# A change to a kernel

A Trainium2 kernel in Tile for eight cores. Each change is traced through the code before it is run; then its result is given, and at the end why.

## The inputs

From the reference program:

~~~python
kernel_name = 'mk_adj_resnorm_d4_adj_r2_622e81'
~~~

The reference program's inputs, by name, type and shape, before any split over the cores:

~~~text
x: bfloat16 [2048, 256]
adj: bfloat16 [2048, 2048]
L0_gnn_W_stack: bfloat16 [2, 256, 512]
L1_gnn_W: bfloat16 [256, 256]
L2_gnn_W_neigh: bfloat16 [256, 256]
L2_gnn_b_neigh: bfloat16 [256]
L2_gnn_W_self: bfloat16 [256, 256]
L2_gnn_b_self: bfloat16 [256]
L3_gnn_W1: bfloat16 [256, 128]
L3_gnn_b1: bfloat16 [128]
L3_gnn_W2: bfloat16 [128, 256]
L3_gnn_b2: bfloat16 [256]
~~~

## The kernel

This version passes the check below.

~~~python
from concourse import mybir, bass
BF = mybir.dt.bfloat16
F32 = mybir.dt.float32
AF = mybir.ActivationFunctionType
ALU = mybir.AluOpType
AX = mybir.AxisListType
ET = mybir.EngineType
def input_shard_spec():
    return {"adj": (("core_a", "core_b", "hbm"), None)}
def kernel(tc, ins, outs):
    nc = tc.nc
    out = outs[0]
    V, A, G, PE, SP = nc.vector, nc.scalar, nc.gpsimd, nc.tensor, nc.sync
    with tc.sbuf_pool(name="sb", bufs=1) as sb, tc.psum_pool(name="ps", bufs=1) as ps, \
            tc.manual_schedule(engines={ET.PE, ET.Activation, ET.DVE, ET.Pool}):
        uid = [0]
        def S(shape, dt=BF, name="s"):
            uid[0] += 1
            return sb.tile([128] + list(shape), dt, name=f"{name}{uid[0]}")
        def B(bank, shape, dt=F32, name="p"):
            uid[0] += 1
            return ps.tile([128] + list(shape), dt, name=f"{name}{uid[0]}", offset=bank * 2048)
        def mm(o, l, r, start, stop, skip=False):
            PE.matmul(o, l, r, start=start, stop=stop, skip_group_check=skip)
        x, adj = ins["x"], ins["adj"]
        W0 = S([2, 512], name="W0")
        W0n = S([2, 512], name="W1g")
        xr = [S([4, 256], name="xr") for _ in range(4)]
        xo = S([2, 256], name="xo")
        ad = [S([2048], name="ad") for _ in range(2)]
        wst = ins["L0_gnn_W_stack"].rearrange("l (t p) e -> p l t e", p=128)
        xv = x.rearrange("(t p) d -> p t d", p=128)
        pid = A.partition_id()
        A.dma_start(out=xo[:], in_=x[bass.ds(pid * 256, 256), :].rearrange("(t p) d -> p t d", p=128))
        SP.dma_start(out=W0[:], in_=wst[:, 0])
        for c in range(4):
            SP.dma_start(out=xr[c][:], in_=xv[:, c * 4:(c + 1) * 4])
        for it in range(2):
            SP.dma_start(out=ad[it][:], in_=adj[it * 128:(it + 1) * 128, :])
        SP.dma_start(out=W0n[:], in_=wst[:, 1])
        wnm = {}
        for k, n in (("L1_gnn_W", 256), ("L2_gnn_W_neigh", 256), ("L2_gnn_W_self", 256), ("L3_gnn_W1", 128)):
            wnm[k] = S([2, n], name="w")
            SP.dma_start(out=wnm[k][:], in_=ins[k].rearrange("(t p) e -> p t e", p=128))
        wnm["L3_gnn_W2"] = S([256], name="w")
        SP.dma_start(out=wnm["L3_gnn_W2"][:], in_=ins["L3_gnn_W2"][:, :])
        brow = {}
        for k, n in (("L2_gnn_b_neigh", 256), ("L2_gnn_b_self", 256), ("L3_gnn_b1", 128), ("L3_gnn_b2", 256)):
            brow[k] = sb.tile([1, n], BF, name="b" + k)
            SP.dma_start(out=brow[k][:], in_=ins[k].rearrange("(o n) -> o n", o=1))
        ones = S([512], name="ones")
        V.memset(ones[:], 1.0)
        ident = S([128], name="ident")
        from concourse.masks import make_identity
        make_identity(nc, ident[:])
        mean = S([128], name="mean")
        V.memset(mean[:], 1.0 / 256)
        epsc = S([1], F32, name="eps")
        V.memset(epsc[:], 1e-5)
        A.preload_act_table_set("natural_log_exp_and_others")
        KG = [S([8, 256], name="KG") for _ in range(2)]
        VG = [S([8, 256], name="VG") for _ in range(2)]
        H1G = [S([8, 256], name="H1G") for _ in range(2)]
        H2G = [S([8, 256], name="H2G") for _ in range(2)]
        TG = [S([8, 128], name="TG") for _ in range(2)]
        HG = [S([8, 128], name="HG") for _ in range(2)]
        YG = [S([8, 256], name="YG") for _ in range(2)]
        allb = [b[:] for g in (KG, VG, H1G, H2G, TG, HG, YG) for b in g]
        with tc.collective(replica_groups=[list(range(8))], shared_outs=allb, sems=14) as cc:
            semi = [0]
            def bcast(dst, src):
                s = cc.sems[semi[0]]
                semi[0] += 1
                inc = cc.remote_dma_broadcast_einops(dst[:], src, remote_sem=s, repeat="R p f -> S p R f")
                return lambda: cc.wait_inc(s, inc, acquire=[dst[:]])
            def tr(o, i):
                PE.transpose(o, i, ident[:])
            def warm(n, bank, rhs=None, cols=512):
                w = B(bank, [512], F32, name="warm")
                for _ in range(n):
                    mm(w[:, 0:cols], ones[:, 0:128], ones[:, 0:cols] if rhs is None else rhs, True, True)
            vc = V.tensor_copy
            ac = A.copy
            def trW(W, *banks):
                ps_ = []
                for w in range(2):
                    pt = B(banks[w], [2, 2, 128], BF)
                    for et in range(2):
                        for dt in range(2):
                            tr(pt[:, et, dt, :], W[:, dt, w * 256 + et * 128: w * 256 + (et + 1) * 128])
                    ps_.append(pt)
                return ps_
            def mmM(WT, bank):
                pm = B(bank, [2, 256], F32)
                for dt in range(2):
                    for et in range(2):
                        mm(pm[:, dt, :], WT[:, 0, et, dt * 128:(dt + 1) * 128], WT[:, 1, et, :], et == 0, et == 1)
                return pm
            xT = S([2, 2048], name="xT")
            def xTtr(c, bank):
                pt = B(bank, [2, 4, 128], BF)
                for t in range(4):
                    for dt in range(2):
                        tr(pt[:, dt, t, :], xr[c][:, t, dt * 128:(dt + 1) * 128])
                return pt
            def xTev(c, pt, ev):
                ev(xT[:, :, c * 512:(c + 1) * 512], pt[:].rearrange("p d t i -> p d (t i)"))
            warm(5, 7)
            pw = trW(W0, 0, 1)
            WT0 = S([2, 2, 256], name="WT")
            vc(WT0[:, 0], pw[0][:].rearrange("p e t d -> p e (t d)"))
            ac(WT0[:, 1], pw[1][:].rearrange("p e t d -> p e (t d)"))
            px = xTtr(0, 2)
            xTev(0, px, vc)
            pm = mmM(WT0, 4)
            M0 = S([2, 256], name="M")
            ac(M0[:], pm[:])
            pt = B(3, [2, 2, 128], BF)
            for dt in range(2):
                for it in range(2):
                    tr(pt[:, dt, it, :], xo[:, it, dt * 128:(dt + 1) * 128])
            xoT = S([2, 256], name="xoT")
            vc(xoT[:], pt[:].rearrange("p d t i -> p d (t i)"))
            px1 = xTtr(1, 5)
            xTev(1, px1, ac)
            px = xTtr(2, 2)
            xTev(2, px, vc)
            QT = [S([2, 128], name="QT") for _ in range(2)]
            pqs = []
            for it in range(2):
                pq = B(6 + it, [2, 128], F32)
                for d2 in range(2):
                    for dt in range(2):
                        mm(pq[:, d2, :], M0[:, dt, d2 * 128:(d2 + 1) * 128], xoT[:, dt, it * 128:(it + 1) * 128], dt == 0, dt == 1)
                pqs.append(pq)
            vc(QT[0][:], pqs[0][:])
            ac(QT[1][:], pqs[1][:])
            px = xTtr(3, 3)
            xTev(3, px, vc)
            st = {}
            def scores(l, it, h, QTt, keys, bank):
                sp = B(bank, [1024], F32, name="S")
                for b in range(2):
                    for dt in range(2):
                        mm(sp[:, b * 512:(b + 1) * 512], QTt[:, dt, :], keys(h, b, dt), dt == 0, dt == 1)
                st[l, it, h] = sp
            def smax(l, it, h, k, pieces=1):
                nmx = st[l, it, "nmx"]
                n = 1024 // pieces
                for q in range(pieces):
                    V.tensor_reduce(nmx[:, k + q:k + q + 1], st[l, it, h][:, q * n:(q + 1) * n], axis=AX.X, op=ALU.max, negate=True)
            def snm(l, it, n):
                nm = S([1], F32, name="nm")
                if n == 2:
                    nmx = st[l, it, "nmx"]
                    V.tensor_tensor(nm[:], nmx[:, 0:1], nmx[:, 1:2], op=ALU.min)
                else:
                    V.tensor_reduce(nm[:], st[l, it, "nmx"][:, 0:n], axis=AX.X, op=ALU.min)
                return nm
            def sexp(l, it, h, nm):
                P = S([1024], name="P")
                s = S([1], F32, name="rs")
                A.activation(P[:], st[l, it, h][:], AF.Exp, bias=nm, accum_out=s[:])
                st[l, it, h, "P"], st[l, it, h, "s"] = P, s
            def ptr(l, it, h, bank):
                pt = B(bank, [8, 128], BF, name="pt")
                for q in range(8):
                    tr(pt[:, q, :], st[l, it, h, "P"][:, q * 128:(q + 1) * 128])
                st[l, it, h, "p"] = pt
            adT = S([16, 256], name="adT")
            adR = adT[:].rearrange("p (r t) i -> p t r i", t=2)
            def pmask(l, it, h):
                T = S([8, 128], name="PT")
                if l == 0:
                    m = adT[:, h * 8:h * 8 + 8, it * 128:(it + 1) * 128]
                else:
                    m = adR[:, h, :, it * 128:(it + 1) * 128]
                V.tensor_tensor(T[:], st[l, it, h, "p"][:], m, op=ALU.mult)
                st[l, it, h, "T"] = T
            def adtr(it, h, bank):
                pt = B(bank, [8, 128], BF)
                for t in range(8):
                    tr(pt[:, t, :], ad[it][:, (h * 8 + t) * 128:(h * 8 + t + 1) * 128])
                return pt
            def adev(it, h, pt, ev):
                ev(adT[:, h * 8:(h + 1) * 8, it * 128:(it + 1) * 128], pt[:])
            k0 = lambda h, b, dt: xT[:, dt, h * 1024 + b * 512: h * 1024 + (b + 1) * 512]
            for l in range(2):
                for it in range(2):
                    st[l, it, "nmx"] = S([4], F32, name="nmx")
            scores(0, 0, 0, QT[0], k0, 0)
            smax(0, 0, 0, 0)
            p0 = adtr(0, 0, 6)
            adev(0, 0, p0, ac)
            scores(0, 0, 1, QT[0], k0, 2)
            p1 = adtr(0, 1, 7)
            adev(0, 1, p1, ac)
            smax(0, 0, 1, 1)
            nm0 = snm(0, 0, 2)
            scores(0, 1, 0, QT[1], k0, 4)
            smax(0, 1, 0, 0)
            sexp(0, 0, 0, nm0[:])
            sexp(0, 0, 1, nm0[:])
            scores(0, 1, 1, QT[1], k0, 6)
            smax(0, 1, 1, 1)
            nm1 = snm(0, 1, 2)
            def av0(it, hs, yT, bs=range(8)):
                for h in hs:
                    for b in bs:
                        t = h * 8 + b
                        for dt in range(2):
                            mm(yT[:, dt, :], xr[t // 4][:, t % 4, dt * 128:(dt + 1) * 128], st[0, it, h, "T"][:, b, :],
                               (h, b, dt) == (0, 0, 0), (h, b) == (1, 7), skip=True)
            def rinv0(it):
                s = S([1], F32, name="st")
                V.tensor_tensor(s[:], st[0, it, 0, "s"][:], st[0, it, 1, "s"][:], op=ALU.add)
                r = S([1], F32, name="ri")
                V.reciprocal(r[:], s[:])
                return r
            def wh0(it, yT, bank, ev):
                ys = S([2, 128], name="yTs")
                ev(ys[:], yT[:])
                o = B(bank, [256], F32, name="o0")
                for dt in range(2):
                    mm(o[:], ys[:, dt, :], W0[:, dt, 0:256], dt == 0, dt == 1)
                return o
            xp, xpT, Vt, QT1 = [None] * 2, [None] * 2, [None] * 2, [None] * 2
            wK, wV = [None] * 2, [None] * 2
            def lk0(it, o, r):
                v = S([256], F32, name="v")
                V.scalar_tensor_tensor(v[:], o[:], r[:], xo[:, it, :], op0=ALU.mult, op1=ALU.add)
                xb = S([256], name="xb")
                V.scalar_tensor_tensor(xb[:], v[:], 0.01, v[:], op0=ALU.mult, op1=ALU.max)
                return v, xb
            def xbtr(xb, bank):
                pt = B(bank, [2, 128], BF)
                for dt in range(2):
                    tr(pt[:, dt, :], xb[:, dt * 128:(dt + 1) * 128])
                return pt
            def epi0(it, pt, ev):
                xpT[it] = S([2, 128], name="xpT")
                ev(xpT[it][:], pt[:])
                wK[it] = bcast(KG[it], xpT[it][:].rearrange("p a b -> p (a b)"))
            pvs = [None] * 2
            def pv0(it, bank):
                pvs[it] = B(bank, [256], F32, name="pv")
                for dt in range(2):
                    mm(pvs[it][:], xpT[it][:, dt, :], W0n[:, dt, 0:256], dt == 0, dt == 1)
            def sendv(it):
                Vt[it] = S([256], name="Vt")
                ac(Vt[it][:], pvs[it][:])
                wV[it] = bcast(VG[it], Vt[it][:])
            def xp_(it, vv):
                xp[it] = S([256], F32, name="xp")
                V.scalar_tensor_tensor(xp[it][:], vv[:], 0.01, vv[:], op0=ALU.mult, op1=ALU.max)
            KGv = [KG[h][:].rearrange("p r (a c) -> p a r c", a=2) for h in range(2)]
            k1 = lambda h, b, dt: KGv[h][:, dt, b * 4:(b + 1) * 4, :]
            def q1(it, bank, ev):
                pq = B(bank, [2, 128], F32)
                for d2 in range(2):
                    for dt in range(2):
                        mm(pq[:, d2, :], M1[:, dt, d2 * 128:(d2 + 1) * 128], xpT[it][:, dt, :], dt == 0, dt == 1)
                QT1[it] = S([2, 128], name="QT1")
                ev(QT1[it][:], pq[:])
            ptr(0, 0, 0, 0)
            p0 = adtr(1, 0, 1)
            ptr(0, 0, 1, 2)
            p1 = adtr(1, 1, 3)
            pmask(0, 0, 0)
            pmask(0, 0, 1)
            adev(1, 0, p0, vc)
            sexp(0, 1, 0, nm1[:])
            sexp(0, 1, 1, nm1[:])
            adev(1, 1, p1, ac)
            yT0 = B(0, [2, 128], F32, name="yT")
            av0(0, [0], yT0)
            ptr(0, 1, 0, 4)
            pmask(0, 1, 0)
            r0 = rinv0(0)
            av0(0, [1], yT0)
            ptr(0, 1, 1, 6)
            pw = trW(W0n, 1, 3)
            WT1 = S([2, 2, 256], name="WT")
            for w in range(2):
                ac(WT1[:, w], pw[w][:].rearrange("p e t d -> p e (t d)"))
            o0 = wh0(0, yT0, 2, vc)
            yT1 = B(5, [2, 128], F32, name="yT")
            av0(1, [0], yT1)
            pmask(0, 1, 1)
            v0, xb0 = lk0(0, o0, r0)
            r1 = rinv0(1)
            av0(1, [1], yT1, range(4))
            pt = xbtr(xb0, 0)
            av0(1, [1], yT1, range(4, 8))
            epi0(0, pt, vc)
            pm = mmM(WT1, 3)
            M1 = S([2, 256], name="M")
            ac(M1[:], pm[:])
            o1 = wh0(1, yT1, 7, vc)
            pdeg = B(6, [2], F32, name="pdeg")
            def degmm(it):
                for t in range(16):
                    mm(pdeg[:, it:it + 1], adT[:, t, it * 128:(it + 1) * 128], ones[:, 0:1], t == 0, t == 15)
            degmm(0)
            v1, xb1 = lk0(1, o1, r1)
            q1(0, 1, ac)
            pt = xbtr(xb1, 4)
            degmm(1)
            epi0(1, pt, vc)
            dg = S([2], F32, name="dg")
            vc(dg[:], pdeg[:])
            xp_(0, v0)
            W1c = S([2, 256], name="W1c")
            WTc = S([2, 512], name="WTc")
            W3c = S([2, 128], name="W3c")
            def center(dst, src, n, b0):
                p = B(b0, [n], F32, name="cm")
                for dt in range(2):
                    mm(p[:], mean[:], src(dt), dt == 0, dt == 1)
                c = S([n], F32, name="cms")
                ac(c[:], p[:])
                for dt in range(2):
                    G.tensor_tensor(dst[:, dt, :], src(dt), c[:], op=ALU.subtract)
            def av1(it, h, bank, bs=range(8)):
                if bs[0] == 0:
                    st[1, it, h, "o"] = B(bank, [256], F32, name="o1")
                o = st[1, it, h, "o"]
                for b in bs:
                    mm(o[:], st[1, it, h, "T"][:, b, :], VG[h][:, b, :], b == 0, b == 7)
            nms = [None] * 2
            def m1b(it):
                smax(1, it, 1, 1)
                nms[it] = snm(1, it, 2)
            def e1b(it):
                e1x(it)
                e1f(it)
            def e1x(it):
                sexp(1, it, 1, nms[it][:])
            def e1f(it):
                f = S([1], F32, name="f")
                A.activation(f[:], st[1, it, "nmx"][:, 0:1], AF.Exp, bias=nms[it][:], scale=-1.0)
                st[1, it, "f"] = f
            wK[0]()
            scores(1, 0, 0, QT1[0], k1, 0)
            smax(1, 0, 0, 0)
            xp_(1, v1)
            q1(1, 5, ac)
            pv0(0, 3)
            sendv(0)
            scores(1, 1, 0, QT1[1], k1, 4)
            ld = S([2], F32, name="ld")
            A.activation(ld[:], dg[:], AF.Ln, bias=1.0)
            ldp = S([2], F32, name="ldp")
            A.activation(ldp[:], dg[:], AF.Ln, bias=epsc[:])
            lnd = S([2], F32, name="lnd")
            G.tensor_scalar(lnd[:], ld[:], -0.5, None, op0=ALU.mult)
            lnu = S([2], F32, name="lnu")
            G.tensor_scalar(lnu[:], ld[:], 0.5, None, op0=ALU.mult)
            epsd = S([2], F32, name="epsd")
            G.tensor_scalar(epsd[:], dg[:], 1e-5, 1e-5, op0=ALU.mult, op1=ALU.add)
            rd = S([2], F32, name="rd")
            G.tensor_scalar(rd[:], dg[:], 1e-5, None, op0=ALU.add)
            epsp = S([2], F32, name="epsp")
            G.tensor_tensor(epsp[:], rd[:], rd[:], op=ALU.mult)
            G.tensor_scalar(epsp[:], epsp[:], 1e-5, None, op0=ALU.mult)
            sexp(1, 0, 0, st[1, 0, "nmx"][:, 0:1])
            smax(1, 1, 0, 0)
            wK[1]()
            scores(1, 0, 1, QT1[0], k1, 2)
            pv0(1, 6)
            sendv(1)
            sexp(1, 1, 0, st[1, 1, "nmx"][:, 0:1])
            ptr(1, 0, 0, 0)
            scores(1, 1, 1, QT1[1], k1, 6)
            m1b(0)
            e1b(0)
            pmask(1, 0, 0)
            ptr(1, 1, 0, 4)
            center(W1c, lambda dt: wnm["L1_gnn_W"][:, dt, :], 256, 5)
            m1b(1)
            e1b(1)
            wV[0]()
            av1(0, 0, 1)
            pmask(1, 1, 0)
            ptr(1, 0, 1, 2)
            pmask(1, 0, 1)
            av1(1, 0, 5, range(4))
            sm = {}
            def sm_s(it):
                s = S([1], F32, name="st")
                V.scalar_tensor_tensor(s[:], st[1, it, 0, "s"][:], st[1, it, "f"][:], st[1, it, 1, "s"][:], op0=ALU.mult, op1=ALU.add)
                sm[it] = s
            def sm_r(it):
                r = S([1], F32, name="ri")
                V.reciprocal(r[:], sm[it][:])
                st[1, it, "r"] = r
            def sm_f(it):
                q = S([1], F32, name="fr")
                V.tensor_tensor(q[:], st[1, it, "r"][:], st[1, it, "f"][:], op=ALU.mult)
                st[1, it, "fr"] = q
            def sm_t(it):
                t1 = S([256], F32, name="t1")
                V.scalar_tensor_tensor(t1[:], st[1, it, 0, "o"][:], st[1, it, "fr"][:], xp[it][:], op0=ALU.mult, op1=ALU.add)
                st[1, it, "t1"] = t1
            def g_v(it):
                v = S([256], F32, name="v")
                V.scalar_tensor_tensor(v[:], st[1, it, 1, "o"][:], st[1, it, "r"][:], st[1, it, "t1"][:], op0=ALU.mult, op1=ALU.add)
                return v
            def g_l(v):
                l = S([256], F32, name="l")
                V.scalar_tensor_tensor(l[:], v[:], 0.01, v[:], op0=ALU.mult, op1=ALU.max)
                return l
            def g_yb(it, l):
                yb = S([256], name="yb")
                V.tensor_tensor(yb[:], l[:], xo[:, it, :], op=ALU.add)
                return yb
            def gat1_y(it, l):
                y = S([256], F32, name="y")
                V.tensor_tensor(y[:], l[:], xo[:, it, :], op=ALU.add)
                return y
            def ln_stats(y):
                s6 = S([6], F32, name="s6")
                V.bn_stats(s6[:], y[:])
                mv = S([2], F32, name="mv")
                V.bn_aggr(mv[:], s6[:])
                return mv
            def lnL(mv, bias):
                L = S([1], F32, name="L")
                A.activation(L[:], mv[:, 1:2], AF.Ln, bias=bias)
                return L
            def rs_of(L, bias=None):
                r = S([1], F32, name="rstd")
                if bias is None:
                    A.activation(r[:], L[:], AF.Exp, scale=-0.5)
                else:
                    A.activation(r[:], L[:], AF.Exp, scale=-0.5, bias=bias)
                return r
            def norm(o, y, mv, r, eng):
                eng.tensor_scalar(o, y[:], mv[:, 0:1], r[:], op0=ALU.subtract, op1=ALU.mult)
            def ytr(yb, bank, ev):
                pt = B(bank, [2, 128], BF)
                for dt in range(2):
                    tr(pt[:, dt, :], yb[:, dt * 128:(dt + 1) * 128])
                yT = S([2, 128], name="yT")
                ev(yT[:], pt[:])
                return yT
            def ymm(yT, W, n, bank):
                p = B(bank, [n], F32, name="u")
                for dt in range(2):
                    mm(p[:], yT[:, dt, :], W[:, dt, :], dt == 0, dt == 1)
                return p
            def scl(p, r, n=256):
                u = S([n], name="u")
                A.activation(u[:], p[:, 0:n], AF.Copy, scale=r[:])
                return u
            sm_s(0)
            ptr(1, 1, 1, 6)
            sm_s(1)
            sm_r(0)
            sm_r(1)
            sm_f(0)
            sm_f(1)
            sm_t(0)
            wV[1]()
            av1(0, 1, 3)
            pmask(1, 1, 1)
            av1(1, 0, 5, range(4, 8))
            v0 = g_v(0)
            av1(1, 1, 7)
            sm_t(1)
            l0 = g_l(v0)
            yb0 = g_yb(0, l0)
            mv0 = ln_stats(yb0)
            v1 = g_v(1)
            pw2 = B(4, [2, 2, 256], BF)
            for w, k in enumerate(("L2_gnn_W_neigh", "L2_gnn_W_self")):
                for ft in range(2):
                    for gt in range(2):
                        tr(pw2[:, ft, w, gt * 128:(gt + 1) * 128], wnm[k][:, gt, ft * 128:(ft + 1) * 128])
            h1s, u1, w1 = [None] * 2, [None] * 2, [None] * 2
            l1 = g_l(v1)
            yT_ = ytr(yb0, 0, ac)
            warm(2, 2)
            L = lnL(mv0, epsc[:])
            r_ = rs_of(L, lnd[:, 0:1])
            pu = ymm(yT_, W1c, 256, 1)
            u1[0] = scl(pu, r_)
            w1[0] = bcast(H1G[0], u1[0][:])
            yb1 = g_yb(1, l1)
            mv1 = ln_stats(yb1)
            warm(3, 2)
            WT2 = S([2, 512], name="WT2")
            vc(WT2[:], pw2[:].rearrange("p f w g -> p f (w g)"))
            yT_ = ytr(yb1, 0, ac)
            warm(2, 2)
            L1_ = lnL(mv1, epsc[:])
            r_ = rs_of(L1_, lnd[:, 1:2])
            pu = ymm(yT_, W1c, 256, 5)
            u1[1] = scl(pu, r_)
            w1[1] = bcast(H1G[1], u1[1][:])
            ru0 = rs_of(L, lnu[:, 0:1])
            ru1 = rs_of(L1_, lnu[:, 1:2])
            for it, (l_, mv_, ru_) in enumerate(((l0, mv0, ru0), (l1, mv1, ru1))):
                y = gat1_y(it, l_)
                h1s[it] = S([256], F32, name="h1s")
                norm(h1s[it][:], y, mv_, ru_, G)
            def ident_mm(o, r):
                mm(o[:], ident[:], r[:], False, False)
            def prop(o, GB, it, h, rs, first, last):
                for R in rs:
                    mm(o[:], adT[:, 2 * R + h, it * 128:(it + 1) * 128], GB[h][:, R, :],
                       first and R == 0, last and R == 7)
            warm(3, 4)
            bbd = [S([256], F32, name="bbd") for _ in range(2)]
            o = [B(2 + 4 * it, [256], F32, name="z") for it in range(2)]
            def more_weights():
                center(W3c, lambda dt: wnm["L3_gnn_W1"][:, dt, :], 128, 3)
                center(WTc, lambda dt: WT2[:, dt, :], 512, 7)
                pb = B(5, [256], F32, name="pb")
                mm(pb[:], ones[0:1, 0:128], brow["L2_gnn_b_neigh"][:], True, False)
                mm(pb[:], ones[0:1, 0:128], brow["L2_gnn_b_self"][:], False, True)
                bb = S([256], F32, name="bb")
                ac(bb[:], pb[:])
                for it in range(2):
                    G.tensor_scalar(bbd[it][:], bb[:], rd[:, it:it + 1], None, op0=ALU.mult)
                return bb
            def layer(o, GB, w, own, resid, eps, nxt, W, n, ebias, fill=None):
                w[0]()
                prop(o[0], GB, 0, 0, range(8), True, False)
                prop(o[1], GB, 1, 0, range(4), True, False)
                if fill:
                    fill()
                ident_mm(o[0], own[0])
                w[1]()
                prop(o[0], GB, 0, 1, range(8), False, True)
                prop(o[1], GB, 1, 0, range(4, 8), False, False)
                ident_mm(o[1], own[1])
                prop(o[1], GB, 1, 1, range(2), False, False)
                ybs, yTs, mvs, pus, rs, us, ws, Ls = ([None] * 2 for _ in range(8))
                def relu_y(it):
                    ybs[it] = S([256], name="yb")
                    V.scalar_tensor_tensor(ybs[it][:], o[it][:], 0.0, resid[it][:], op0=ALU.max, op1=ALU.add)
                    mvs[it] = ln_stats(ybs[it])
                def send(it):
                    Ls[it] = lnL(mvs[it], eps(it))
                    rs[it] = rs_of(Ls[it])
                    pus[it] = ymm(yTs[it], W[:, :, 0:min(n, 256)], min(n, 256), 1 + 4 * it)
                    us[it] = scl(pus[it], rs[it], min(n, 256))
                    ws[it] = bcast(nxt[it], us[it][:])
                relu_y(0)
                yTs[0] = ytr(ybs[0], 0, ac)
                prop(o[1], GB, 1, 1, range(2, 8), False, True)
                relu_y(1)
                send(0)
                yTs[1] = ytr(ybs[1], 4, ac)
                send(1)
                rr = [rs_of(Ls[it], ebias(it)) for it in range(2)] if ebias else rs
                if n > 256:
                    pus = [ymm(yTs[it], W[:, :, 256:n], n - 256, 4 * it) for it in range(2)]
                def residual(dt=F32):
                    res = []
                    for it in range(2):
                        y = S([256], F32, name="y")
                        V.scalar_tensor_tensor(y[:], o[it][:], 0.0, resid[it][:], op0=ALU.max, op1=ALU.add)
                        res.append(S([256], dt, name="res"))
                        norm(res[it][:], y, mvs[it], rr[it], G)
                    return res
                return ws, pus, rr, residual
            w2, pus, rr, h2f = layer(o, H1G, w1, u1, h1s, lambda it: epsd[:, it:it + 1], H2G, WTc, 512, lambda it: ldp[:, it:it + 1], more_weights)
            warm(4, 1)
            hs = [S([256], name="hs") for _ in range(2)]
            for it in range(2):
                V.scalar_tensor_tensor(hs[it][:], pus[it][:], rr[it][:], bbd[it][:], op0=ALU.mult, op1=ALU.add)
            h2p = h2f()
            o_ = o
            o = [B(3 + 4 * it, [256], F32, name="z") for it in range(2)]
            wt, pus, rr, h3f = layer(o, H2G, w2, hs, h2p, lambda it: epsp[:, it:it + 1], TG, W3c, 128, None)
            h3 = h3f(BF)
            wh = [None, None]
            warm(2, 0)
            p = [B(2 + 4 * it, [128], F32, name="hid") for it in range(2)]
            for it in range(2):
                mm(p[it][:], ones[0:1, 0:128], brow["L3_gnn_b1"][:], True, False)
            for h in range(2):
                wt[h]()
                for it in range(2):
                    for R in range(8):
                        mm(p[it][:], adT[:, 2 * R + h, it * 128:(it + 1) * 128], TG[h][:, R, :], False, h == 1 and R == 7)
            for it in range(2):
                hid = S([128], name="hid")
                A.activation(hid[:], p[it][:], AF.Relu)
                wh[it] = bcast(HG[it], hid[:])
            z = [B(3 + 4 * it, [128], F32, name="zh") for it in range(2)]
            o = [B(4 * it, [256], F32, name="o4") for it in range(2)]
            for it in range(2):
                mm(o[it][:], ones[0:1, 0:128], brow["L3_gnn_b2"][:], True, False)
                mm(o[it][:], ident[:], h3[it][:], False, False)
            for it in range(2):
                for h in range(2):
                    if it == 0:
                        wh[h]()
                    for R in range(8):
                        mm(z[it][:], HG[h][:, R, :], adT[:, 2 * R + h, it * 128:(it + 1) * 128], h == 0 and R == 0, h == 1 and R == 7)
            wy = [None, None]
            zs = [S([128], name="zs") for _ in range(2)]
            for it in range(2):
                ac(zs[it][:], z[it][:])
                mm(o[it][:], zs[it][:], wnm["L3_gnn_W2"][:], False, True)
            s6 = [S([6], F32, name="s6") for _ in range(2)]
            mvs = [S([2], F32, name="mv") for _ in range(2)]
            for it in range(2):
                V.bn_stats(s6[it][:], o[it][:])
            for it in range(2):
                V.bn_aggr(mvs[it][:], s6[it][:])
            rs = [rs_of(lnL(mvs[it], epsc[:])) for it in range(2)]
            for it in range(2):
                yb = S([256], name="yb")
                norm(yb[:], o[it], mvs[it], rs[it], V)
                wy[it] = bcast(YG[it], yb[:])
            ov = out.rearrange("(r t p) d -> p t r d", t=2, p=128)
            for it in range(2):
                wy[it]()
                SP.dma_start(out=ov[:, it], in_=YG[it][:])
~~~

## The check

Each version is built for the chip and then run in the instruction-level simulator with its race detector on. The run must end, and the outputs must be finite and agree with the reference within bounds. A version can fail by a data race, a semaphore race, a deadlock, NaN or inf, wrong values, a read of memory that it has not written, or a refusal by the build. The simulator fills memory that was never written with NaN and refuses most reads of bytes that still belong to an earlier tile. Tile gives a tile its slot at its first write; tiles of one tag take their slots in the order in which the code first writes them, while other ready work may be reordered; a deadlock over slots is found when the kernel is built. The race detector takes semaphore waits and drains, with what follows from them, as order. Queue order serves between TensorE's matmuls and transposes, except in the row-tile case below; on another engine it does not order a compute instruction's write after an earlier compute instruction's read, whatever the distance. It also counts as data races, when nothing orders them, two engines on one PSUM bank and 32-partition quadrant, reads included; two matmuls from different row tiles of one tiling mode into one bank and quadrant; and two Pool instructions in which different Q7 cores both read or both write the same 16 partitions, the cores being counted from each operand's start partition. A wait on an engine's compute instruction covers its earlier compute instructions. Most reads of SBUF or PSUM bytes last written under another tensor's name are refused, padding included.

## Change 1, to the kernel above

~~~diff
--- before.py
+++ after.py
@@ -32,9 +32,17 @@
         xv = x.rearrange("(t p) d -> p t d", p=128)
         pid = A.partition_id()
         A.dma_start(out=xo[:], in_=x[bass.ds(pid * 256, 256), :].rearrange("(t p) d -> p t d", p=128))
-        SP.dma_start(out=W0[:], in_=wst[:, 0])
+        for w in range(2):
+            SP.dma_start(out=W0[:, :, w * 256:(w + 1) * 256], in_=wst[:, 0, :, w * 256:(w + 1) * 256])
+        brow = {}
+        for k, n in (("L2_gnn_b_neigh", 256), ("L2_gnn_b_self", 256), ("L3_gnn_b1", 128), ("L3_gnn_b2", 256)):
+            brow[k] = sb.tile([1, n], BF, name="b" + k)
+        load_b = lambda k: SP.dma_start(out=brow[k][:], in_=ins[k].rearrange("(o n) -> o n", o=1))
         for c in range(4):
             SP.dma_start(out=xr[c][:], in_=xv[:, c * 4:(c + 1) * 4])
+            if c == 0:
+                load_b("L2_gnn_b_neigh")
+                load_b("L2_gnn_b_self")
         for it in range(2):
             SP.dma_start(out=ad[it][:], in_=adj[it * 128:(it + 1) * 128, :])
         SP.dma_start(out=W0n[:], in_=wst[:, 1])
@@ -44,10 +52,8 @@
             SP.dma_start(out=wnm[k][:], in_=ins[k].rearrange("(t p) e -> p t e", p=128))
         wnm["L3_gnn_W2"] = S([256], name="w")
         SP.dma_start(out=wnm["L3_gnn_W2"][:], in_=ins["L3_gnn_W2"][:, :])
-        brow = {}
-        for k, n in (("L2_gnn_b_neigh", 256), ("L2_gnn_b_self", 256), ("L3_gnn_b1", 128), ("L3_gnn_b2", 256)):
-            brow[k] = sb.tile([1, n], BF, name="b" + k)
-            SP.dma_start(out=brow[k][:], in_=ins[k].rearrange("(o n) -> o n", o=1))
+        load_b("L3_gnn_b1")
+        load_b("L3_gnn_b2")
         ones = S([512], name="ones")
         V.memset(ones[:], 1.0)
         ident = S([128], name="ident")
@@ -81,6 +87,7 @@
                     mm(w[:, 0:cols], ones[:, 0:128], ones[:, 0:cols] if rhs is None else rhs, True, True)
             vc = V.tensor_copy
             ac = A.copy
+            gc = G.tensor_copy
             def trW(W, *banks):
                 ps_ = []
                 for w in range(2):
@@ -105,14 +112,14 @@
                 return pt
             def xTev(c, pt, ev):
                 ev(xT[:, :, c * 512:(c + 1) * 512], pt[:].rearrange("p d t i -> p d (t i)"))
-            warm(5, 7)
+            warm(4, 7)
             pw = trW(W0, 0, 1)
             WT0 = S([2, 2, 256], name="WT")
-            vc(WT0[:, 0], pw[0][:].rearrange("p e t d -> p e (t d)"))
-            ac(WT0[:, 1], pw[1][:].rearrange("p e t d -> p e (t d)"))
+            ac(WT0[:, 0], pw[0][:].rearrange("p e t d -> p e (t d)"))
+            vc(WT0[:, 1], pw[1][:].rearrange("p e t d -> p e (t d)"))
             px = xTtr(0, 2)
+            pm = mmM(WT0, 4)
             xTev(0, px, vc)
-            pm = mmM(WT0, 4)
             M0 = S([2, 256], name="M")
             ac(M0[:], pm[:])
             pt = B(3, [2, 2, 128], BF)
@@ -121,10 +128,8 @@
                     tr(pt[:, dt, it, :], xo[:, it, dt * 128:(dt + 1) * 128])
             xoT = S([2, 256], name="xoT")
             vc(xoT[:], pt[:].rearrange("p d t i -> p d (t i)"))
-            px1 = xTtr(1, 5)
-            xTev(1, px1, ac)
-            px = xTtr(2, 2)
-            xTev(2, px, vc)
+            px = xTtr(1, 5)
+            xTev(1, px, ac)
             QT = [S([2, 128], name="QT") for _ in range(2)]
             pqs = []
             for it in range(2):
@@ -135,8 +140,10 @@
                 pqs.append(pq)
             vc(QT[0][:], pqs[0][:])
             ac(QT[1][:], pqs[1][:])
+            px = xTtr(2, 2)
+            xTev(2, px, vc)
             px = xTtr(3, 3)
-            xTev(3, px, vc)
+            xTev(3, px, ac)
             st = {}
             def scores(l, it, h, QTt, keys, bank):
                 sp = B(bank, [1024], F32, name="S")
@@ -193,11 +200,11 @@
             p0 = adtr(0, 0, 6)
             adev(0, 0, p0, ac)
             scores(0, 0, 1, QT[0], k0, 2)
-            p1 = adtr(0, 1, 7)
-            adev(0, 1, p1, ac)
             smax(0, 0, 1, 1)
             nm0 = snm(0, 0, 2)
             scores(0, 1, 0, QT[1], k0, 4)
+            p1 = adtr(0, 1, 7)
+            adev(0, 1, p1, gc)
             smax(0, 1, 0, 0)
             sexp(0, 0, 0, nm0[:])
             sexp(0, 0, 1, nm0[:])
@@ -510,26 +517,21 @@
                 for R in rs:
                     mm(o[:], adT[:, 2 * R + h, it * 128:(it + 1) * 128], GB[h][:, R, :],
                        first and R == 0, last and R == 7)
-            warm(3, 4)
+            center(WTc, lambda dt: WT2[:, dt, :], 512, 7)
+            center(W3c, lambda dt: wnm["L3_gnn_W1"][:, dt, :], 128, 3)
+            pb = B(4, [256], F32, name="pb")
+            mm(pb[:], ones[0:1, 0:128], brow["L2_gnn_b_neigh"][:], True, False)
+            mm(pb[:], ones[0:1, 0:128], brow["L2_gnn_b_self"][:], False, True)
+            bb = S([256], F32, name="bb")
+            ac(bb[:], pb[:])
             bbd = [S([256], F32, name="bbd") for _ in range(2)]
+            for it in range(2):
+                G.tensor_scalar(bbd[it][:], bb[:], rd[:, it:it + 1], None, op0=ALU.mult)
             o = [B(2 + 4 * it, [256], F32, name="z") for it in range(2)]
-            def more_weights():
-                center(W3c, lambda dt: wnm["L3_gnn_W1"][:, dt, :], 128, 3)
-                center(WTc, lambda dt: WT2[:, dt, :], 512, 7)
-                pb = B(5, [256], F32, name="pb")
-                mm(pb[:], ones[0:1, 0:128], brow["L2_gnn_b_neigh"][:], True, False)
-                mm(pb[:], ones[0:1, 0:128], brow["L2_gnn_b_self"][:], False, True)
-                bb = S([256], F32, name="bb")
-                ac(bb[:], pb[:])
-                for it in range(2):
-                    G.tensor_scalar(bbd[it][:], bb[:], rd[:, it:it + 1], None, op0=ALU.mult)
-                return bb
-            def layer(o, GB, w, own, resid, eps, nxt, W, n, ebias, fill=None):
+            def layer(o, GB, w, own, resid, eps, nxt, W, n, ebias):
                 w[0]()
                 prop(o[0], GB, 0, 0, range(8), True, False)
                 prop(o[1], GB, 1, 0, range(4), True, False)
-                if fill:
-                    fill()
                 ident_mm(o[0], own[0])
                 w[1]()
                 prop(o[0], GB, 0, 1, range(8), False, True)
@@ -544,15 +546,18 @@
                 def send(it):
                     Ls[it] = lnL(mvs[it], eps(it))
                     rs[it] = rs_of(Ls[it])
-                    pus[it] = ymm(yTs[it], W[:, :, 0:min(n, 256)], min(n, 256), 1 + 4 * it)
                     us[it] = scl(pus[it], rs[it], min(n, 256))
                     ws[it] = bcast(nxt[it], us[it][:])
                 relu_y(0)
                 yTs[0] = ytr(ybs[0], 0, ac)
-                prop(o[1], GB, 1, 1, range(2, 8), False, True)
+                ymm_ = lambda it: ymm(yTs[it], W[:, :, 0:min(n, 256)], min(n, 256), 1 + 4 * it)
+                prop(o[1], GB, 1, 1, range(2, 7), False, True)
+                pus[0] = ymm_(0)
+                prop(o[1], GB, 1, 1, range(7, 8), False, True)
                 relu_y(1)
                 send(0)
                 yTs[1] = ytr(ybs[1], 4, ac)
+                pus[1] = ymm_(1)
                 send(1)
                 rr = [rs_of(Ls[it], ebias(it)) for it in range(2)] if ebias else rs
                 if n > 256:
@@ -566,8 +571,8 @@
                         norm(res[it][:], y, mvs[it], rr[it], G)
                     return res
                 return ws, pus, rr, residual
-            w2, pus, rr, h2f = layer(o, H1G, w1, u1, h1s, lambda it: epsd[:, it:it + 1], H2G, WTc, 512, lambda it: ldp[:, it:it + 1], more_weights)
-            warm(4, 1)
+            w2, pus, rr, h2f = layer(o, H1G, w1, u1, h1s, lambda it: epsd[:, it:it + 1], H2G, WTc, 512, lambda it: ldp[:, it:it + 1])
+            warm(3, 1)
             hs = [S([256], name="hs") for _ in range(2)]
             for it in range(2):
                 V.scalar_tensor_tensor(hs[it][:], pus[it][:], rr[it][:], bbd[it][:], op0=ALU.mult, op1=ALU.add)
@@ -595,22 +600,25 @@
             for it in range(2):
                 mm(o[it][:], ones[0:1, 0:128], brow["L3_gnn_b2"][:], True, False)
                 mm(o[it][:], ident[:], h3[it][:], False, False)
-            for it in range(2):
-                for h in range(2):
-                    if it == 0:
-                        wh[h]()
-                    for R in range(8):
-                        mm(z[it][:], HG[h][:, R, :], adT[:, 2 * R + h, it * 128:(it + 1) * 128], h == 0 and R == 0, h == 1 and R == 7)
             wy = [None, None]
             zs = [S([128], name="zs") for _ in range(2)]
-            for it in range(2):
-                ac(zs[it][:], z[it][:])
-                mm(o[it][:], zs[it][:], wnm["L3_gnn_W2"][:], False, True)
+            def z3(it, h):
+                for R in range(8):
+                    mm(z[it][:], HG[h][:, R, :], adT[:, 2 * R + h, it * 128:(it + 1) * 128], h == 0 and R == 0, h == 1 and R == 7)
+            wh[0]()
+            z3(0, 0)
+            wh[1]()
+            z3(0, 1)
+            z3(1, 0)
+            ac(zs[0][:], z[0][:])
+            mm(o[0][:], zs[0][:], wnm["L3_gnn_W2"][:], False, True)
+            z3(1, 1)
+            ac(zs[1][:], z[1][:])
+            mm(o[1][:], zs[1][:], wnm["L3_gnn_W2"][:], False, True)
             s6 = [S([6], F32, name="s6") for _ in range(2)]
             mvs = [S([2], F32, name="mv") for _ in range(2)]
             for it in range(2):
                 V.bn_stats(s6[it][:], o[it][:])
-            for it in range(2):
                 V.bn_aggr(mvs[it][:], s6[it][:])
             rs = [rs_of(lnL(mvs[it], epsc[:])) for it in range(2)]
             for it in range(2):
~~~

### Trace

1. Hunks in diff order.
 - `W0` is loaded in two column halves. `brow` tiles are made earlier, and the two L2 bias rows load after `xr[0]`.
 - The L3 bias loads keep their place through `load_b`.
 - A new name `gc = G.tensor_copy` appears.
 - `warm(4, 7)` replaces `warm(5, 7)`. The two `WT0` evacuations swap engines, and `mmM(WT0, 4)` moves before `xTev(0, px, vc)`.
 - `xTtr(1, 5)` stays, `xTtr(2, 2)` moves after `QT`, and `xTev(3)` goes to ScalarE.
 - `adtr(0, 1, 7)` moves after `scores(0, 1, 0, ...)`, and its evacuation becomes `adev(0, 1, p1, gc)`.
 - `more_weights` is inlined before `layer`, with `pb` in bank 4 instead of 5; `warm(3, 4)` is gone.
 - `ymm` for `pus` moves out of `send` and splits the bank-6 `prop` at R=7.
 - `warm(3, 1)` replaces `warm(4, 1)`.
 - The hidden-layer tail becomes `z3` calls, and `bn_aggr` joins the `bn_stats` loop.

2. `W0` halves. w=0 writes columns 0..255 of both dt rows; w=1 writes 256..511. The source slice `wst[:, 0, :, w*256:...]` has shape [128, 2, 256], equal to the destination. Together they cover all 512 columns, and `trW(W0, 0, 1)` reads w*256+et*128 up to 512. Both halves are written before that read under the name `W0`, and Tile supplies the waits.

3. `brow` rows. The lambda binds `k` as its parameter, so `load_b("L2_gnn_b_neigh")` fills [1, 256] from a 256-long input. All four keys are loaded: two at c == 0, two after `L3_gnn_W2`. The first reader is `mm(pb[:], ones[0:1, 0:128], brow["L2_gnn_b_neigh"][:], ...)`, far later. Nothing is left unwritten.

4. Start of the chain. `pw` sits in banks 0 and 1; `ac(WT0[:, 0], ...)` reads bank 0 and `vc(WT0[:, 1], ...)` bank 1, which are different banks. `px` is in bank 2, `pm` in bank 4 needs both `WT0` halves, and the `xo` transposes use bank 3. With `xTev(0, px, vc)` issued later on VectorE, does the PE wait on something VectorE can only do afterwards? `mmM` needs only `vc(WT0[:, 1])`, already ahead of it in VectorE's list. No cycle forms there.

5. Banks 5, 6, 7, 2, 3 follow. `xTtr(1, 5)` is a fresh bank. `pq` uses 6 and 7, and bank 7 held the `warm` tile, whose only accessors are TensorE. `xTtr(2, 2)` reuses bank 2 after `xTev(0, px, vc)`, and that copy stands before `vc(xoT...)` in VectorE's list. `xTtr(3, 3)` reuses bank 3 after `vc(xoT[:], ...)`. `xT` chunks 0..3 are all written at columns c*512 before `k0` reads them: h=0 takes 0..1023 and h=1 takes 1024..2047.

6. The `adtr`/`gc` hunk. `adtr(it, h, bank)` starts with `pt = B(bank, [8, 128], BF)`, and `B` is `ps.tile(..., offset=bank * 2048)` from `tc.psum_pool`. So for `p1 = adtr(0, 1, 7)` the tile is 8*128*2 = 2048 bytes, exactly bank 7 of PSUM. `adev(0, 1, p1, gc)` then runs `ev(adT[:, 8:16, 0:128], pt[:])` with `ev` equal to `G.tensor_copy`. The output is `adT` in SBUF, which is legal; the input is `p1` in PSUM.

7. Is that input legal for GpSimd? The Trainium skill's PSUM page gives GpSimd neither PSUM read nor write, and says any GpSimd operation with a PSUM operand fails the compiler back end's verifier with "GPSIMD Instructions cannot access PSUM". Could Tile move the instruction elsewhere? It is named on `nc.gpsimd` through `G`, not through `nc.any`, so the engine is fixed. No line stages `p1` into SBUF first. The suspicion stands.

8. Do the other Pool operations avoid PSUM? `center` does `ac(c[:], p[:])` and then `G.tensor_tensor(dst, src(dt), c[:])`, all in SBUF. `bb` is copied by `ac` before `G.tensor_scalar(bbd...)`. `norm(..., G)` reads `y`, `mv` and `r`, SBUF tiles. Hence `gc` on `p1` is the only Pool access to PSUM.

9. Bank 7's neighbours. `scores(0, 1, 0, ..., 4)` takes banks 4 and 5, and `scores(0, 1, 1, ..., 6)` takes 6 and 7, so it must follow the `p1` copy. `QT[1]`'s `ac` has released the earlier bank-7 `pq`. Ordering by itself is not a problem here.

10. Inlined weights. `center(WTc, ..., 512, 7)` fills 512 fp32 = 2048 bytes of bank 7 after `g_v(1)` read the `av1(1, 1, 7)` result. `center(W3c, ..., 3)` follows `g_v(0)`, the reader of bank 3. `pb` in bank 4 follows `vc(WT2[:], pw2...)`. The `z` tiles in banks 2 and 6 do not touch these.

11. `ymm_` split. `pus[0]` writes bank 1 while the `o[1]` group in bank 6 is open, and the two share no zero region. `prop(..., range(2, 7), False, True)` never reaches R=7, so `stop` is set only in `range(7, 8)`. `send` uses `pus[it]`, assigned before each call. For `TG`, n=128 gives `W[:, :, 0:128]`.

12. Tail. z3(0,0) starts at R=0 in bank 3 and z3(0,1) stops it; z3(1,0) and z3(1,1) do the same in bank 7. `wh[0]()` and `wh[1]()` each run once, before the first `HG[0]` and `HG[1]` reads. `ac(zs[0][:], z[0][:])` reads bank 3 while the PE writes bank 7. `o` in banks 0 and 4 closes after each `zs`. Sums are unchanged.

13. Weighing. The data flow elsewhere closes. The single fault is the Pool copy out of bank 7, present on every schedule and a static operand rule, so it should surface while the kernel is built, before any race or value can count. Refusal by the build is expected.

Verdict before the run: the build refuses it (chance of passing: 3 in 100).

### Result

The version was refused by the build.

~~~text
ValueError: I-300 (InstTensorCopy): ins[0], tensor 'p60_291', is in PSUM, which the Pool engine (nc.gpsimd) cannot read or write, and the compiler refuses it. Issue this instruction on nc.vector or nc.scalar, or give it a tensor in SBUF
~~~

## Trying a fix

Steps 6 to 8 found it: `ins[0]` of the InstTensorCopy I-300, tensor 'p60_291' in PSUM, is the `p1` tile that `adev(0, 1, p1, gc)` gives to Pool. The copy needs an engine that reads PSUM; `ac` supplies one without moving the new place of the copy.

~~~diff
--- before.py
+++ after.py
@@ -205,5 +205,5 @@
             scores(0, 1, 0, QT[1], k0, 4)
             p1 = adtr(0, 1, 7)
-            adev(0, 1, p1, gc)
+            adev(0, 1, p1, ac)
             smax(0, 1, 0, 0)
             sexp(0, 0, 0, nm0[:])
~~~

ScalarE reads bank 7 and writes `adT` in SBUF, so no Pool instruction keeps a PSUM operand. The copy stands before both `sexp(0, 0, ...)` calls in ScalarE's list and needs only the bank-7 transposes, and `scores(0, 1, 1, QT[1], k0, 6)` waits for it, so no cycle arises. No tile is added. What remains is a second fault in the reordered banks or the tail that the refusal hid; steps 9 to 12 speak against one. Chance of passing: 93 in 100.

The patched version passed the check.

The run confirms that moving this one copy off Pool lifts the refusal, and that nothing else in the version fails the check; the patched version was not run on a chip. The patch cures the fault. It gives up the copy's move to Pool and leaves `gc` defined but unused. `vc` in the same line is another engine that may read PSUM.

## Why change 1 failed

The deciding rule is in the message and also in the Trainium skill's PSUM page: GpSimd neither reads nor writes PSUM. In the kernel before the change the same evacuation was `adev(0, 1, p1, ac)`, on ScalarE, which may read PSUM; that protected it. The place of the copy after `scores(0, 1, 0, QT[1], k0, 4)` has no part in the refusal.

On a chip. The build refuses this version, so no program exists and nothing reaches a chip.

The trace in hindsight. Steps 6 and 7 decided it, and both hold: the tile's pool, then the engine's reach. Step 11 is incomplete: its "bank 6" holds for the first `layer` call, where `o` is at 2 + 4*it; in the second, at 3 + 4*it, `o[1]` is in bank 7. Bank 1 is apart from both. Step 8's claim of a single Pool access to PSUM is borne out by the printed lines, but its list leaves out the `G` operations that make `lnd`, `lnu`, `epsd`, `rd` and `epsp`, all on SBUF tiles, and `make_identity`, whose body is not printed, though its tile is in SBUF. No second fault was named, and none showed. The patched version keeps the `W0` halves, early biases, inlined centring, `ymm_` split and `z3` order, and also the later place of `adtr(0, 1, 7)`, so the doubts of steps 2 to 5 and 9 to 12 are settled for the check.

To carry over. When a change hands an evacuation helper a different engine's copy, look up which pool its source tile came from; a PSUM tile may go to VectorE or ScalarE, never to GpSimd, whether as an input or as an output.
